# Causal mask for the self-attention row maxima moved from an extra TensorE matmul to a fused VectorE add-and-reduce

A Trainium2 kernel in raw Bass, reviewed for correctness before it was run.

## The reference

~~~python
import numpy as np
import jax
import jax.numpy as jnp
def _softmax(x, axis=-1):
    return jax.nn.softmax(x, axis=axis)
def _gelu(x):
    return jax.nn.gelu(x, approximate=True)
def _silu(x):
    return jax.nn.silu(x)
def _sigmoid(x):
    return jax.nn.sigmoid(x)
def _layernorm(x, axis=-1, eps=1e-05):
    m = jnp.mean(x, axis=axis, keepdims=True)
    v = jnp.var(x, axis=axis, keepdims=True)
    return (x - m) / jnp.sqrt(v + eps)
def _scatter_add(tgt, idx, src, axis=0):
    return tgt.at[idx].add(src)
def _segment_sum(src, seg, n):
    return jax.ops.segment_sum(src, seg, n)
kernel_name = 'mk_xattn_ffn_d1_seqx_r4_787368'
def setup_inputs(seed: int=0):
    np.random.seed(seed)
    _w = jnp.asarray
    def _rec_inputs():
        import jax
        import jax.numpy as jnp
        _rk = jax.random.key(seed)
        x = 7.22e-05 + 1 * jax.random.normal(jax.random.fold_in(_rk, 1), (8, 512, 256), jnp.float32)
        _lenS = 512 - jax.random.randint(jax.random.fold_in(_rk, 7), (8,), 0, max(1, 512 // 4) + 1, jnp.int32)
        _lenS2 = 1601 - jax.random.randint(jax.random.fold_in(_rk, 8), (8,), 0, max(1, 1601 // 4) + 1, jnp.int32)
        _ctx_1024P = jax.random.normal(jax.random.fold_in(_rk, 11), (8, 16, 256), jnp.float32)
        _ctx_1024c = jax.random.dirichlet(jax.random.fold_in(_rk, 511), 0.3 * jnp.ones((16,), jnp.float32), (8, 1601))
        _ctx_1024t = jnp.einsum('bsk,bkd->bsd', _ctx_1024c, _ctx_1024P)
        _ctx_1024t = _ctx_1024t * jax.lax.rsqrt(jnp.mean(jnp.square(_ctx_1024t)) + 1e-12) * 0.953939
        ctx_1024 = 4.13588e-05 + 0.999923 * (_ctx_1024t + 0.3 * jax.random.normal(jax.random.fold_in(_rk, 611), (8, 1601, 256), jnp.float32))
        return (x, ctx_1024)
    x, ctx_1024 = _rec_inputs()
    def _L0_xattn_setup():
        import jax, jax.numpy as jnp
        import numpy as np
        DIM = 256
        HEADS = 16
        HEAD_DIM = DIM // HEADS
        key = jax.random.key(seed)
        ks = jax.random.split(key, 11)
        B, Sq, Skv = (4, 512, 512)
        s = 1.0 / np.sqrt(DIM)
        return {'query': jax.random.normal(ks[0], (B, Sq, DIM), jnp.float32), 'key': jax.random.normal(ks[1], (B, Skv, DIM), jnp.float32), 'value': jax.random.normal(ks[2], (B, Skv, DIM), jnp.float32), 'Wq': jax.random.normal(ks[3], (DIM, DIM), jnp.float32) * s, 'bq': jnp.zeros((DIM,), jnp.float32), 'Wk': jax.random.normal(ks[4], (DIM, DIM), jnp.float32) * s, 'bk': jnp.zeros((DIM,), jnp.float32), 'Wv': jax.random.normal(ks[5], (DIM, DIM), jnp.float32) * s, 'bv': jnp.zeros((DIM,), jnp.float32), 'Wo': jax.random.normal(ks[6], (DIM, DIM), jnp.float32) * s, 'bo': jnp.zeros((DIM,), jnp.float32)}
    _L0_xattn_all = _L0_xattn_setup()
    _L0_xattn_in = {k: v for k, v in _L0_xattn_all.items() if k in ('Wq', 'bq', 'Wk', 'bk', 'Wv', 'bv', 'Wo', 'bo')}
    del _L0_xattn_all
    def _L0_ffn_setup():
        import jax, jax.numpy as jnp
        import numpy as np
        EMBED = 256
        HEADS = 16
        HEAD_DIM = EMBED // HEADS
        NUM_EXPERTS = 8
        TOP_K = 2
        HIDDEN = (int(2 * (4 * EMBED) / 3) + 63) // 64 * 64
        SEQ = 512
        BATCH = 2
        ROPE_BASE = 10000.0
        EPS = 1e-06
        def _rope_tables(seq_len, dim):
            inv_freq = 1.0 / ROPE_BASE ** (np.arange(0, dim, 2, dtype=np.float32) / dim)
            t = np.arange(seq_len, dtype=np.float32)
            freqs = np.einsum('i,j->ij', t, inv_freq)
            emb = np.concatenate([freqs, freqs], axis=-1)
            return (jnp.asarray(np.cos(emb)), jnp.asarray(np.sin(emb)))
        def _rotate_half(x):
            x1, x2 = jnp.split(x, 2, axis=-1)
            return jnp.concatenate([-x2, x1], axis=-1)
        def _rmsnorm(x, w):
            return x * jax.lax.rsqrt(jnp.mean(x * x, axis=-1, keepdims=True) + EPS) * w
        def _attention(x, wq, wk, wv, wo):
            B, S, _ = x.shape
            q = (x @ wq).reshape(B, S, HEADS, HEAD_DIM).transpose(0, 2, 1, 3)
            k = (x @ wk).reshape(B, S, HEADS, HEAD_DIM).transpose(0, 2, 1, 3)
            v = (x @ wv).reshape(B, S, HEADS, HEAD_DIM).transpose(0, 2, 1, 3)
            cos, sin = _rope_tables(S, HEAD_DIM)
            cos = cos[None, None]
            sin = sin[None, None]
            q = q * cos + _rotate_half(q) * sin
            k = k * cos + _rotate_half(k) * sin
            scale = HEAD_DIM ** (-0.5)
            scores = jnp.einsum('bhqd,bhkd->bhqk', q, k) * scale
            causal = jnp.triu(jnp.ones((S, S), bool), k=1)
            scores = jnp.where(causal, -jnp.inf, scores)
            attn = jax.nn.softmax(scores, axis=-1)
            out = jnp.einsum('bhqk,bhkd->bhqd', attn, v)
            out = out.transpose(0, 2, 1, 3).reshape(B, S, EMBED)
            return out @ wo
        def _moe(x, w_router, wg, wu, wd):
            B, S, E = x.shape
            xf = x.reshape(-1, E)
            logits = xf @ w_router
            probs = jax.nn.softmax(logits, axis=-1)
            topw, topi = jax.lax.top_k(probs, TOP_K)
            topw = topw / jnp.sum(topw, axis=-1, keepdims=True)
            combine = jnp.sum(jax.nn.one_hot(topi, NUM_EXPERTS, dtype=xf.dtype) * topw[..., None], axis=1)
            g = jax.nn.silu(jnp.einsum('td,xdh->txh', xf, wg))
            u = jnp.einsum('td,xdh->txh', xf, wu)
            eo = jnp.einsum('txh,xhd->txd', g * u, wd)
            out = jnp.einsum('txd,tx->td', eo, combine)
            return out.reshape(B, S, E)
        key = jax.random.key(seed)
        ks = jax.random.split(key, 12)
        s = 0.02
        return {'x': jax.random.normal(ks[0], (BATCH, SEQ, EMBED), jnp.float32), 'wq': jax.random.normal(ks[1], (EMBED, EMBED), jnp.float32) * s, 'wk': jax.random.normal(ks[2], (EMBED, EMBED), jnp.float32) * s, 'wv': jax.random.normal(ks[3], (EMBED, EMBED), jnp.float32) * s, 'wo': jax.random.normal(ks[4], (EMBED, EMBED), jnp.float32) * s, 'w_router': jax.random.normal(ks[5], (EMBED, NUM_EXPERTS), jnp.float32) * s, 'wg': jax.random.normal(ks[6], (NUM_EXPERTS, EMBED, HIDDEN), jnp.float32) * s, 'wu': jax.random.normal(ks[7], (NUM_EXPERTS, EMBED, HIDDEN), jnp.float32) * s, 'wd': jax.random.normal(ks[8], (NUM_EXPERTS, HIDDEN, EMBED), jnp.float32) * s, 'g1': jnp.ones((EMBED,), jnp.float32), 'g2': jnp.ones((EMBED,), jnp.float32)}
    _L0_ffn_all = _L0_ffn_setup()
    _L0_ffn_in = {k: v for k, v in _L0_ffn_all.items() if k in ('wq', 'wk', 'wv', 'wo', 'w_router', 'wg', 'wu', 'wd', 'g1', 'g2')}
    del _L0_ffn_all
    return {'x': x, 'ctx_1024': ctx_1024, 'L0_xattn_Wq': _L0_xattn_in['Wq'], 'L0_xattn_bq': _L0_xattn_in['bq'], 'L0_xattn_Wk': _L0_xattn_in['Wk'], 'L0_xattn_bk': _L0_xattn_in['bk'], 'L0_xattn_Wv': _L0_xattn_in['Wv'], 'L0_xattn_bv': _L0_xattn_in['bv'], 'L0_xattn_Wo': _L0_xattn_in['Wo'], 'L0_xattn_bo': _L0_xattn_in['bo'], 'L0_ffn_wq': _L0_ffn_in['wq'], 'L0_ffn_wk': _L0_ffn_in['wk'], 'L0_ffn_wv': _L0_ffn_in['wv'], 'L0_ffn_wo': _L0_ffn_in['wo'], 'L0_ffn_w_router': _L0_ffn_in['w_router'], 'L0_ffn_wg': _L0_ffn_in['wg'], 'L0_ffn_wu': _L0_ffn_in['wu'], 'L0_ffn_wd': _L0_ffn_in['wd'], 'L0_ffn_g1': _L0_ffn_in['g1'], 'L0_ffn_g2': _L0_ffn_in['g2']}
def reference(x, ctx_1024, L0_xattn_Wq, L0_xattn_bq, L0_xattn_Wk, L0_xattn_bk, L0_xattn_Wv, L0_xattn_bv, L0_xattn_Wo, L0_xattn_bo, L0_ffn_wq, L0_ffn_wk, L0_ffn_wv, L0_ffn_wo, L0_ffn_w_router, L0_ffn_wg, L0_ffn_wu, L0_ffn_wd, L0_ffn_g1, L0_ffn_g2):
    import jax
    import jax.numpy as jnp
    def _L0_xattn_ref(query, key, value, Wq, bq, Wk, bk, Wv, bv, Wo, bo):
        import jax, jax.numpy as jnp
        import numpy as np
        DIM = 256
        HEADS = 16
        HEAD_DIM = DIM // HEADS
        B = query.shape[0]
        scale = HEAD_DIM ** (-0.5)
        q = (query @ Wq.T + bq).reshape(B, -1, HEADS, HEAD_DIM)
        k = (key @ Wk.T + bk).reshape(B, -1, HEADS, HEAD_DIM)
        v = (value @ Wv.T + bv).reshape(B, -1, HEADS, HEAD_DIM)
        scores = jnp.einsum('bqhd,bkhd->bhqk', q, k) * scale
        attn = jax.nn.softmax(scores, axis=-1)
        out = jnp.einsum('bhqk,bkhd->bqhd', attn, v).reshape(B, -1, DIM)
        return out @ Wo.T + bo
    def _L0_ffn_ref(x, wq, wk, wv, wo, w_router, wg, wu, wd, g1, g2):
        import jax, jax.numpy as jnp
        import numpy as np
        EMBED = 256
        HEADS = 16
        HEAD_DIM = EMBED // HEADS
        NUM_EXPERTS = 8
        TOP_K = 2
        HIDDEN = (int(2 * (4 * EMBED) / 3) + 63) // 64 * 64
        SEQ = 512
        BATCH = 2
        ROPE_BASE = 10000.0
        EPS = 1e-06
        def _rope_tables(seq_len, dim):
            inv_freq = 1.0 / ROPE_BASE ** (np.arange(0, dim, 2, dtype=np.float32) / dim)
            t = np.arange(seq_len, dtype=np.float32)
            freqs = np.einsum('i,j->ij', t, inv_freq)
            emb = np.concatenate([freqs, freqs], axis=-1)
            return (jnp.asarray(np.cos(emb)), jnp.asarray(np.sin(emb)))
        def _rotate_half(x):
            x1, x2 = jnp.split(x, 2, axis=-1)
            return jnp.concatenate([-x2, x1], axis=-1)
        def _rmsnorm(x, w):
            return x * jax.lax.rsqrt(jnp.mean(x * x, axis=-1, keepdims=True) + EPS) * w
        def _attention(x, wq, wk, wv, wo):
            B, S, _ = x.shape
            q = (x @ wq).reshape(B, S, HEADS, HEAD_DIM).transpose(0, 2, 1, 3)
            k = (x @ wk).reshape(B, S, HEADS, HEAD_DIM).transpose(0, 2, 1, 3)
            v = (x @ wv).reshape(B, S, HEADS, HEAD_DIM).transpose(0, 2, 1, 3)
            cos, sin = _rope_tables(S, HEAD_DIM)
            cos = cos[None, None]
            sin = sin[None, None]
            q = q * cos + _rotate_half(q) * sin
            k = k * cos + _rotate_half(k) * sin
            scale = HEAD_DIM ** (-0.5)
            scores = jnp.einsum('bhqd,bhkd->bhqk', q, k) * scale
            causal = jnp.triu(jnp.ones((S, S), bool), k=1)
            scores = jnp.where(causal, -jnp.inf, scores)
            attn = jax.nn.softmax(scores, axis=-1)
            out = jnp.einsum('bhqk,bhkd->bhqd', attn, v)
            out = out.transpose(0, 2, 1, 3).reshape(B, S, EMBED)
            return out @ wo
        def _moe(x, w_router, wg, wu, wd):
            B, S, E = x.shape
            xf = x.reshape(-1, E)
            logits = xf @ w_router
            probs = jax.nn.softmax(logits, axis=-1)
            topw, topi = jax.lax.top_k(probs, TOP_K)
            topw = topw / jnp.sum(topw, axis=-1, keepdims=True)
            combine = jnp.sum(jax.nn.one_hot(topi, NUM_EXPERTS, dtype=xf.dtype) * topw[..., None], axis=1)
            g = jax.nn.silu(jnp.einsum('td,xdh->txh', xf, wg))
            u = jnp.einsum('td,xdh->txh', xf, wu)
            eo = jnp.einsum('txh,xhd->txd', g * u, wd)
            out = jnp.einsum('txd,tx->td', eo, combine)
            return out.reshape(B, S, E)
        h = x + _attention(_rmsnorm(x, g1), wq, wk, wv, wo)
        y = h + _moe(_rmsnorm(h, g2), w_router, wg, wu, wd)
        return y
    x = x + _L0_xattn_ref(_layernorm(x, axis=-1), ctx_1024, ctx_1024, L0_xattn_Wq, L0_xattn_bq, L0_xattn_Wk, L0_xattn_bk, L0_xattn_Wv, L0_xattn_bv, L0_xattn_Wo, L0_xattn_bo)
    x = x + _L0_ffn_ref(_layernorm(x, axis=-1), L0_ffn_wq, L0_ffn_wk, L0_ffn_wv, L0_ffn_wo, L0_ffn_w_router, L0_ffn_wg, L0_ffn_wu, L0_ffn_wd, L0_ffn_g1, L0_ffn_g2)
    return x
_drawn_inputs = setup_inputs
def setup_inputs(seed=0):
    import zlib
    import numpy as np
    out = dict(_drawn_inputs(seed))
    spreads = {'L0_xattn_bq': (0.0, 0.413),
     'L0_xattn_bk': (0.0, 0.8),
     'L0_xattn_bv': (0.0, 0.1),
     'L0_xattn_bo': (0.0, 0.1),
     'L0_ffn_g1': (1.0, 0.6),
     'L0_ffn_g2': (1.0, 0.6)}
    factors = {'L0_ffn_wq': 8.0,
     'L0_ffn_wk': 8.0,
     'L0_ffn_w_router': 6.149,
     'L0_ffn_wg': 5.634,
     'L0_ffn_wu': 5.576,
     'L0_ffn_wd': 5.566}
    for name, (base, spread) in spreads.items():
        noise = np.random.default_rng([zlib.crc32(name.encode()), seed]).standard_normal(out[name].shape)
        drawn = base * np.exp(spread * noise) if base else spread * noise
        out[name] = jnp.asarray(drawn.astype(out[name].dtype))
    for name, factor in factors.items():
        out[name] = (out[name] * factor).astype(out[name].dtype)
    return out
~~~

## The kernel before

This version passed the check below.

Parts that the change does not touch are left out, as marked.

~~~python
import concourse.bass as bass
from concourse import mybir
from contextlib import ExitStack
F32 = mybir.dt.float32
BF16 = mybir.dt.bfloat16
I32 = mybir.dt.int32
U32 = mybir.dt.uint32
ALU = mybir.AluOpType
ACT = mybir.ActivationFunctionType
AX = mybir.AxisListType
P = 128
DIM = 256
KC = DIM // P
HEADS = 16
HD = DIM // HEADS
GH = 4
GROUPS = HEADS // GH
GR = GH * HD
SEQ = 512
QT = SEQ // P
CTX = 1601
EXPERTS = 8
SPARE_ROW = 8 * SEQ
HIDDEN = 704
HC = -(-HIDDEN // P)
HLAST = HIDDEN - (HC - 1) * P
HHALF = HIDDEN // 2
SCALE = HD ** -0.5
MASKED = -1e30
LN_EPS = 1e-5
RMS_EPS = 1e-6
K_PARTS = (0, 1, 2, 0, 1, 0)
Q_PARTS = (0, 0, 0, 1, 1, 2)
PAIRS = len(K_PARTS)
SROWS = PAIRS * HD
MROWS = SROWS + 3
VW = 32
class Prog:
    def __init__(self, nc, stack, stage):
        self.nc, self.stack, self.stage, self.sems = nc, stack, stage, []
    def sb(self, name, shape, dt=F32, side="left"):
        return self.stack.enter_context(self.nc.sbuf_tensor(self.stage + name, shape, dt, side=side))
    def ps(self, name, shape, dt=F32):
        return self.stack.enter_context(self.nc.psum_tensor(self.stage + name, shape, dt))
    def sem(self, name):
        self.sems.append(self.stack.enter_context(self.nc.semaphore(self.stage + name)))
# ... lines 47 to 51 left out
def prepare_weights(nc, w, keep):
    with ExitStack() as stack:
# ... lines 54 to 64 left out
        with nc.Block() as block:
# ... lines 66 to 71 left out
            def _(act):
                for n in ("bq", "bk"):
                    for c in range(KC):
                        act.dma_start(keep[n][:, c:c + 1],
                                      w[n].rearrange("(h c d) -> c d h", c=KC, d=HD // KC)[c].unsqueeze(2),
                                      allow_slow_non_contiguous=True).then_inc(small_in, 16)
                act.dma_start(keep["g1"][:, :], w["g1"].rearrange("(c p) -> p c", p=P),
                              allow_slow_non_contiguous=True).then_inc(small_in, 16)
                for n in ("bv", "bo", "g2"):
                    act.dma_start(keep[n][:, :], w[n].partition_broadcast(P)).then_inc(small_in, 16)
# ... lines 82 to 110 left out
            def _(dve):
# ... lines 112 to 124 left out
                dve.wait_ge(consts_in, 16)
                for n in ("ident", "mask_q", "before"):
                    last = nc.vector.tensor_copy(keep[n + "_b"][:, :], keep[n][:, :])
                last.then_inc(turned_kept, 1)
                dve.wait_ge(turned_kept, 1)
        p.clear()
def turns(eng, steps, parts, last=()):
    deep = max(lag for lag, _ in parts)
    for t in range(deep):
        for lag, part in parts:
# ... lines 135 to 146 left out
class Norms:
# ... lines 148 to 167 left out
    def mean_square(self, nc, dve, rows):
# ... lines 169 to 171 left out
        dve.drain()
        return nc.vector.tensor_tensor(self.ms[:, :], self.square[:, :], self.mv2[:, :, 1], ALU.add)
def with_next(eng, batches, N, body, ahead=1):
    def at(b, c):
# ... lines 176 to 181 left out
def project_inputs(nc, ctx_in, x_in, k_parts, v_rows, q_parts, keep, batches, packs):
    chunks = [(o, min(SEQ, CTX - o)) for o in range(0, CTX, SEQ)]
    CHUNKS = len(chunks)
    ITEMS = CHUNKS + 1
    N = 2 * ITEMS
    assert CHUNKS % 2 == 0 and batches % 2 == 0
    class Step:
# ... lines 189 to 197 left out
        def tiles(self):
            return [(t, min(P, self.size - t * P)) for t in range(-(-self.size // P))]
    def steps(eng, body, ahead=1):
        with_next(eng, batches // 2, N, lambda now, later: body(Step(now), later and Step(later)), ahead)
    with ExitStack() as stack:
        p = Prog(nc, stack, "in_")
# ... lines 204 to 230 left out
        SENT = 16 * 3
        VSENT = 16
        with nc.Block() as block:
            @block.sync
            def _(sp):
# ... lines 236 to 239 left out
                def load(st):
# ... lines 241 to 245 left out
                    else:
                        sp.dma_start(rows[st.item][0:st.size, 0, :], src).then_inc(rows_in[st.item], 16)
                def step(st, later):
                    if later and st.tokens:
                        sp.wait_ge(norm_ready, st.row + 1)
                        load(later)
                    elif later:
                        sp.wait_ge(turned, st.n + 1)
                        load(later)
                    if not st.tokens:
                        sp.wait_ge(v_ready, st.chunk + 2)
                        dst = v_rows[st.row, st.start:st.start + st.size, :]
# ... lines 258 to 264 left out
                    for a in range(3):
                        sp.dma_start(dst[st.row, a, :, st.start:st.start + st.size]
                                     .rearrange("(c p) n -> p c n", p=P),
                                     parts[st.item][a][:, :, 0:st.size]).then_inc(sent[st.item], 16)
                def step_and_packs(st, later):
                    step(st, later)
                    if later is None and not st.tokens:
                        if st.item == 0:
                            for item in range(CHUNKS):
# ... lines 274 to 284 left out
            def _(pe):
                pe.sem_inc(k_done, 2)
                def turn(st):
# ... lines 288 to 297 left out
                    last.then_inc(turned, 1)
                def step(st, later):
                    if later:
                        turn(later)
                    pe.wait_ge(xT_ready, st.n + 3)
                    pe.wait_ge(high_ready, st.n + 1)
# ... lines 304 to 320 left out
            def _(dve):
# ... lines 322 to 340 left out
                def take_v(st):
                    dve.wait_ge(v_done, st.chunk + 1)
                    dve.wait_ge(v_sent[st.item % 2], (st.row * (CHUNKS // 2) + st.item // 2 + 1) * VSENT)
                    for t, m in st.tiles():
                        last = nc.vector.tensor_tensor(vb[st.item % 2][0:m, t, :], ps_v[0:m, t, :], keep["bv"][0:m, :],
                                                       ALU.add)
                    last.then_inc(v_ready, 1)
                def step(st, later):
                    if later:
                        copy(later)
                    dve.wait_ge(high_ready, st.n + 2)
                    dve.wait_ge(low_ready, st.n + 1)
                    nc.vector.tensor_tensor(rest[st.par][:, :, 0:st.size], full[st.par][:, :, 0:st.size],
                                            parts[st.item][0][:, :, 0:st.size], ALU.subtract).then_inc(rest_ready, 1)
                    if not st.tokens:
                        take_v(st)
                    if st.item == 0:
# ... lines 358 to 363 left out
            def _(act):
                act.sem_inc(high_ready, 1)
                def step(st, later):
                    act.wait_ge(k_done, st.n + 3)
                    act.wait_ge(rest_ready, st.n + 1)
# ... lines 369 to 381 left out
            def _(pool):
                pool.sem_inc(low_ready, 2)
                packs.set_early_ones(pool)
                def step(st, later):
                    mid, low = parts[st.item][1:]
                    pool.wait_ge(rest_ready, st.n + 3)
# ... lines 388 to 394 left out
BUFS = 4
class Unit:
    def __init__(self, i, r):
# ... lines 398 to 402 left out
        self.columns = slice(g * GR, (g + 1) * GR)
        self.odd = r % 2
        self.buf = r % BUFS
    def next(self, d):
        return Unit(self.i, self.r + d)
    def loads(self, bufs):
        return self.i * (4 // bufs) + self.r // bufs + 1
class Packs:
    def __init__(self, nc, stack, q_parts, k_parts, v_rows, kv, causal):
        self.nc, self.kv, self.causal = nc, kv, causal
        self.q_parts, self.k_parts, self.v_rows = q_parts, k_parts, v_rows
        self.p = Prog(nc, stack, "att_self_" if causal else "att_cross_")
        self.vbufs = 4 if causal else 2
        self.kp, self.qp = [], []
        for _ in range(BUFS if causal else BUFS - 1):
            self.add_pack(self.p)
        self.va = [self.p.sb(f"v_tiles{i}", [P, -(-kv // P), GH, VW]) for i in range(self.vbufs)]
# ... lines 420 to 422 left out
    def add_pack(self, p):
        i = len(self.kp)
        self.kp.append(p.sb(f"k_pack{i}", [P, GH, self.kv], BF16))
        self.qp.append(p.sb(f"q_pack{i}", [P, GH, SEQ], BF16))
    def vbuf(self, v):
        return v.r % self.vbufs
    def set_ones(self, pool, first, end):
        for kp in self.kp[first:end]:
            self.nc.gpsimd.memset(kp[SROWS:MROWS, :, :], 1.0).then_inc(self.ones_set, 1)
    def set_early_ones(self, pool):
        early = len(self.kp)
        self.set_ones(pool, 0, early)
        pool.wait_ge(self.ones_set, early)
# ... lines 436 to 439 left out
    def load_kq(self, eng, v):
        for r in range(PAIRS):
            eng.dma_start(self.kp[v.buf][r * HD:(r + 1) * HD, :, :],
                         self.k_parts[v.batch, K_PARTS[r], :, :].rearrange("(d h) n -> d h n", d=HD)[:, v.heads, :],
                         max_dma_last_dim=self.kv * 2).then_inc(self.kq_in[v.buf], 16)
            eng.dma_start(self.qp[v.buf][r * HD:(r + 1) * HD, :, :],
                         self.q_parts[v.batch, Q_PARTS[r], :, :].rearrange("(d h) n -> d h n", d=HD)[:, v.heads, :],
                         max_dma_last_dim=SEQ * 2).then_inc(self.kq_in[v.buf], 16)
    def load_v(self, eng, v):
        for j in range(GH):
            src = self.v_rows[v.batch, :, v.columns.start + j * HD:v.columns.start + (j + 1) * HD]
            if self.kv >= P:
                eng.dma_start(self.va[self.vbuf(v)][:, 0:self.kv // P, j, 0:HD],
                             src[0:self.kv // P * P, :].rearrange("(t p) v -> p t v", p=P))\
                  .then_inc(self.v_in[self.vbuf(v)], 16)
            if self.kv % P:
                eng.dma_start(self.va[self.vbuf(v)][0:self.kv % P, self.kv // P, j, 0:HD], src[self.kv // P * P:self.kv, :])\
                  .then_inc(self.v_in[self.vbuf(v)], 16)
def attention(nc, packs, out_rows, kv, causal, keep, units, beside=None):
    tiles = [(t, min(P, kv - t * P)) for t in range(-(-kv // P))]
    NT = len(tiles)
    STEPS = NT * GH
    RING = 8
    LAG = 5
    VBUFS = packs.vbufs
    if causal:
        pieces = [(j, q, 0, 0, (q + 1) * P) for j in range(GH) for q in range(QT)]
        PIECES = 1
    else:
        PIECES = 4
        span = -(-kv // PIECES)
        starts = [min(i * (kv // PIECES), kv - span) for i in range(PIECES)]
        pieces = [(j, q, i, starts[i], span) for j in range(GH) for q in range(QT) for i in range(PIECES)]
    SBUFS = 4
    NP = len(pieces)
    SLOTS = NP + 1
    TAIL = 15
    KT = 3 if causal else 6
    step_of = [STEPS - TAIL + (k - NP) * STEPS / NP for k in range(NP)]
    EARLY = sum(s < 0 for s in step_of)
    assert EARLY > KT and (units - 4) % 4 == 0
    with ExitStack() as stack:
        p = Prog(nc, stack, packs.p.stage)
        late = BUFS - len(packs.kp)
        for _ in range(late):
            packs.add_pack(p)
        kp, qp, va = packs.kp, packs.qp, packs.va
        pr = p.sb("probs", [P, RING, SEQ])
        nmax = [p.sb(f"neg_max{i}", [P, GH * QT, PIECES]) for i in range(2)]
        nm = p.sb("neg_max_merged", [P, GH * QT])
        nm_rest = p.sb("neg_max_rest", [P, GH * QT])
        nm_parts = p.sb("neg_max_parts", [P, P // (GH * QT), GH * QT], BF16)
        nm_rows = p.sb("neg_max_rows", [3 * GH * QT, P], BF16)
        ob = [p.sb(f"out_buf{i}", [P, SEQ]) for i in range(2)]
        ps_s = [p.ps(f"ps_s{i}", [P, SEQ]) for i in range(SBUFS)]
        ps_st = [p.ps(f"ps_st{i}", [P, SEQ]) for i in range(3)]
        ps_o = p.ps("ps_o", [P, SEQ])
        ones_set, kq_in, v_in = packs.ones_set, packs.kq_in, packs.v_in
        m_rows_in = p.sem("m_rows_in")
        st_done = p.sem("st_done")
        exp_done = p.sem("exp_done")
        cut_done = p.sem("cut_done")
        pv_done = p.sem("pv_done")
        s_done = p.sem("s_done")
        s_read = p.sem("s_read")
        m_merged = p.sem("m_merged")
        m_step = p.sem("m_step")
        m_split = p.sem("m_split")
        m_read = p.sem("m_read")
        pool_turn = p.sem("pool_turn")
        o_read = p.sem("o_read")
        o_sent = [p.sem(f"o_sent{i}") for i in range(2)]
        KQ = 16 * 2 * PAIRS
        VLOADS = 16 * GH * ((1 if kv >= P else 0) + (1 if kv % P else 0))
        bank_of_step = [s % 3 for s in range(STEPS - 1)] + [1]
        assert STEPS % 3 == 1
        def bank_age(s):
            return next(d for d in range(1, 6) if bank_of_step[(s - d) % STEPS] == bank_of_step[s])
        def turn(v, k):
            return v.n * SLOTS + (k + (k >= KT) - 1)
        def bank_of(v, k):
            return (v.r * SLOTS + k + (k >= KT) - 1) % SBUFS
        def bank_of_max(v, last):
            return ((v.r + 1) * SLOTS - 1 + (0 if last else KT)) % SBUFS
        def in_order(u, after):
            out = []
            if after >= 1:
                out += [(step_of[k], "piece", u.next(1), k) for k in range(EARLY, NP)]
                out.append((step_of[NP - 1], "split", u.next(1), 0))
                if after >= 2:
                    out += [(step_of[k] + STEPS, "piece", u.next(2), k) for k in range(KT)]
                out.append((step_of[KT] + STEPS, "turn", u.next(1), int(after < 2)))
                if after >= 2:
                    out += [(step_of[k] + STEPS, "piece", u.next(2), k) for k in range(KT, EARLY)]
            return out
        def before_all():
            u0 = Unit(0, 0)
            out = [(0, "piece0", u0, k) for k in range(NP)] + [(0, "split", u0, 0)]
            out += [(0, "piece", u0.next(1), k) for k in range(KT)] + [(0, "turn", u0, 0)]
            return out + [(0, "piece", u0.next(1), k) for k in range(KT, EARLY)]
        with nc.Block() as block:
            @block.sync
            def _(sp):
                def send_out(v):
                    sp.wait_ge(o_read, v.n + 2)
                    sp.dma_start(out_rows[v.n, :, :], ob[v.odd][:, :]).then_inc(o_sent[v.odd], 16)
                def next_values(u, after, before):
                    if after >= VBUFS - 1:
                        if before:
                            sp.wait_ge(pv_done, u.n * STEPS + RING)
                        packs.load_v(sp, u.next(VBUFS - 1))
                def unit(u, after, before=True):
                    if not causal:
                        next_values(u, after, before)
                    if after >= 3:
                        if before:
                            sp.wait_ge(st_done, u.n * STEPS + RING)
                        packs.load_kq(sp, u.next(3))
                    if causal:
                        next_values(u, after, before)
                    if before:
                        send_out(u.next(-1))
                for k in range(2):
                    sp.sem_inc(o_sent[k], 16)
                for r in range(1, 3):
                    packs.load_kq(sp, Unit(0, r))
                for r in range(VBUFS - 1):
                    packs.load_v(sp, Unit(0, r))
                unit(Unit(0, 0), units - 1, False)
                for i in range(units // 4 - 1):
                    for r in range(1, 5):
                        unit(Unit(i, r), 3)
                for r in range(1, 4):
                    unit(Unit(units // 4 - 1, r), 3 - r)
                send_out(Unit(units // 4 - 1, 3))
                for k in range(2):
                    sp.wait_ge(o_sent[k], 16 * (units // 2 + 1))
            @block.tensor
            def _(pe):
                pe.sem_inc(st_done, RING)
                pe.sem_inc(pv_done, RING)
                def maxima(what, v, k):
                    if what in ("piece", "piece0"):
                        j, q, _, s, w = pieces[k]
                        bank = bank_of(v, k) if what == "piece" else k % SBUFS
                        if k == 0:
                            pe.wait_ge(kq_in[v.buf], v.loads(BUFS) * KQ)
                        if what == "piece" and k == KT + SBUFS - 1:
                            pe.wait_ge(m_read, v.n)
                        else:
                            turned_between = what == "piece" and KT <= k < KT + SBUFS - 1
                            pe.wait_ge(s_read, v.n * NP + (k + 1 + turned_between))
                        mm = nc.tensor.matmul(ps_s[bank][:, 0:w], qp[v.buf][0:SROWS, j, q * P:(q + 1) * P],
                                              kp[v.buf][0:SROWS, j, s:s + w], start=True, stop=not causal)
                        if causal:
                            mm = nc.tensor.matmul(ps_s[bank][:, w - P:w], keep["ident_b"][:, :],
                                                  keep["mask_q_b"][:, :], start=False, stop=True)
                        mm.then_inc(s_done, 1)
                    elif what == "turn":
                        pe.wait_ge(s_read, (v.n + 1) * NP + (1 if k else KT + 1))
                        pe.wait_ge(m_split, v.n + 1)
                        nc.tensor.transpose(ps_s[bank_of_max(v, k)][:, 0:P // 2].bitcast(BF16),
                                            nm_parts[:, :, :].rearrange("p a q -> p (a q)"), keep["ident_b"][:, :])\
                          .then_inc(s_done, 1)
                def scores(u, s):
                    t, j = s // GH, s % GH
                    rows = tiles[t][1]
                    q0 = t * P if causal else 0
                    pe.wait_ge(exp_done, u.n * STEPS + s - bank_age(s) + 4)
                    mm = nc.tensor.matmul(ps_st[bank_of_step[s]][0:rows, q0:SEQ], kp[u.buf][0:MROWS, j, t * P:t * P + rows],
                                          qp[u.buf][0:MROWS, j, q0:SEQ], start=True, stop=True)
                    mm.then_inc(st_done, 1)
                def products(u, t):
                    rows = tiles[t][1]
                    q0 = t * P if causal else 0
                    if t == 0:
                        pe.wait_ge(v_in[packs.vbuf(u)], u.loads(VBUFS) * VLOADS)
                        pe.wait_ge(o_read, u.n + 1)
                    if causal:
                        pe.wait_ge(cut_done, u.n * STEPS + (t + 1) * GH)
                    else:
                        pe.wait_ge(exp_done, u.n * STEPS + t * GH + GH - 1 + 4)
                    for j in range(GH):
                        nc.tensor.matmul(ps_o[j * VW:(j + 1) * VW, q0:SEQ],
                                         va[packs.vbuf(u)][0:rows, t, j, :],
                                         pr[0:rows, (u.odd * STEPS + t * GH + j) % RING, q0:SEQ],
                                         start=(t == 0), stop=(t == NT - 1)).then_inc(pv_done, 1)
                def unit(u, after, before=True):
                    todo = in_order(u, after)
                    pe.wait_ge(m_rows_in, (u.n + 1) * 16 + 1)
                    for s in range(STEPS):
                        scores(u, s)
                        while todo and todo[0][0] < s + 0.5:
                            maxima(*todo.pop(0)[1:])
                        if s % GH == GH - 1:
                            if s >= GH:
                                products(u, s // GH - 1)
                            elif before:
                                products(u.next(-1), NT - 1)
                        while todo and (todo[0][0] < s + 1 or s == STEPS - 1):
                            maxima(*todo.pop(0)[1:])
                for event in before_all():
                    maxima(*event[1:])
                pe.wait_ge(ones_set, BUFS + 2 * VBUFS + 1)
                unit(Unit(0, 0), units - 1, False)
                for i in range(units // 4 - 1):
                    for r in range(1, 5):
                        unit(Unit(i, r), 3)
                for r in range(1, 4):
                    unit(Unit(units // 4 - 1, r), 3 - r)
                products(Unit(units // 4 - 1, 3), NT - 1)
            @block.vector
            def _(dve):
                dve.sem_inc(s_read, SBUFS)
                if beside and beside[0]:
                    beside[0](dve)
                def maxima(what, v, k):
                    if what == "split" and PIECES > 1:
                        dve.wait_ge(s_read, (v.n + 1) * NP + SBUFS)
                        nc.vector.tensor_reduce(nm[:, :], nmax[v.odd][:, :, :], AX.X, ALU.min).then_inc(m_merged, 1)
                    if what not in ("piece", "piece0"):
                        return
                    j, q, i, _, w = pieces[k]
                    at, bank = (turn(v, k), bank_of(v, k)) if what == "piece" else (k, k % SBUFS)
                    dve.wait_ge(s_done, at + 1)
                    nc.vector.tensor_reduce(nmax[v.odd][:, j * QT + q, i:i + 1], ps_s[bank][:, 0:w], AX.X, ALU.max,
                                            negate=True).then_inc(s_read, 1)
                def unit(u, after):
                    for event in in_order(u, after):
                        maxima(*event[1:])
                for event in before_all():
                    maxima(*event[1:])
                unit(Unit(0, 0), units - 1)
                for i in range(units // 4 - 1):
                    for r in range(1, 5):
                        unit(Unit(i, r), 3)
                for r in range(1, 4):
                    unit(Unit(units // 4 - 1, r), 3 - r)
            @block.gpsimd
            def _(pool):
                nc.gpsimd.memset(nm_parts[:, 3:, :], 0.0).then_inc(ones_set, 1)
                pool.wait_ge(ones_set, BUFS - late + 2 * VBUFS + 1)
                packs.set_ones(pool, BUFS - late, BUFS)
                pool.wait_ge(ones_set, BUFS + 2 * VBUFS + 1)
                LINKS = 3
                def split(v):
                    done = [0]
                    def link(ins):
                        done[0] += 1
                        ins.then_inc(m_step, 1)
                        pool.wait_ge(m_step, v.n * LINKS + done[0])
                    if PIECES > 1:
                        pool.wait_ge(m_merged, v.n + 1)
                        full = nm[:, :]
                    else:
                        pool.wait_ge(s_read, (v.n + 1) * NP + SBUFS)
                        full = nmax[v.odd][:, :, 0]
                    pool.sem_inc(pool_turn, 1)
                    link(nc.gpsimd.tensor_copy(nm_parts[:, 0, :], full))
                    link(nc.gpsimd.tensor_tensor(nm_rest[:, :], full, nm_parts[:, 0, :], ALU.subtract))
                    pool.sem_inc(pool_turn, 1)
                    link(nc.gpsimd.tensor_copy(nm_parts[:, 1, :], nm_rest[:, :]))
                    nc.gpsimd.tensor_tensor(nm_parts[:, 2, :], nm_rest[:, :], nm_parts[:, 1, :], ALU.subtract)\
                      .then_inc(m_split, 1)
                def cut_later(u, s):
                    q0 = s // GH * P
                    pool.wait_ge(exp_done, u.n * STEPS + s + 4)
                    pool.sem_inc(pool_turn, 1)
                    diagonal = pr[:, (u.odd * STEPS + s) % RING, q0:q0 + P]
                    nc.gpsimd.affine_select(out=diagonal, in_=diagonal, pattern=[[1, P]], base=0, channel_multiplier=-1,
                                            compare_op=ALU.is_ge, fill=0.0).then_inc(cut_done, 1)
                def unit(u, after):
# ... lines 712 to 715 left out
                    if beside:
                        beside[1](pool, u.i + u.r // 4, u.r % 4)
                if causal:
                    split(Unit(0, 0))
                    unit(Unit(0, 0), units - 1)
# ... lines 721 to 730 left out
            def _(act):
# ... lines 732 to 735 left out
                def exponential(u, s):
                    t = s // GH
                    rows = tiles[t][1]
                    q0 = t * P if causal else 0
                    act.wait_ge(st_done, u.n * STEPS + s + 1 + RING)
                    act.wait_ge(pv_done, u.n * STEPS + s + 1)
                    nc.scalar.activation(pr[0:rows, (u.odd * STEPS + s) % RING, q0:SEQ],
                                         ps_st[bank_of_step[s]][0:rows, q0:SEQ], ACT.Exp).then_inc(exp_done, 1)
                def copy_max(v, last):
                    act.wait_ge(s_done, (v.n + 1) * SLOTS + (0 if last else KT))
                    act.wait_ge(m_rows_in, v.n * 16 + 1)
                    nc.scalar.copy(nm_rows[:, :], ps_s[bank_of_max(v, last)][0:3 * GH * QT, 0:P // 2]
                                   .bitcast(BF16)).then_inc(m_read, 1)
                def send_max(v):
                    act.wait_ge(m_read, v.n + 1)
                    act.dma_start(qp[v.buf][SROWS:MROWS, :, :].rearrange("a j n -> a (j n)"), nm_rows[:, :])\
                       .then_inc(m_rows_in, 16)
                def take_out(u):
                    act.wait_ge(pv_done, (u.n + 1) * STEPS + RING)
                    act.wait_ge(o_sent[u.odd], u.loads(2) * 16)
                    nc.scalar.copy(ob[u.odd][:, :], ps_o[:, :]).then_inc(o_read, 1)
                def unit(u, after, before=True):
                    turned_at = [int(e[0]) for e in in_order(u, after) if e[1] == "turn"]
                    for s in range(STEPS):
                        if s == LAG and before:
                            take_out(u.next(-1))
                        exponential(u, s)
                        if turned_at and s == min(turned_at[0], STEPS - 1):
                            copy_max(u.next(1), after < 2)
                        if turned_at and s == min(turned_at[0] + 1, STEPS - 1):
                            send_max(u.next(1))
                copy_max(Unit(0, 0), False)
                send_max(Unit(0, 0))
                unit(Unit(0, 0), units - 1, False)
                for i in range(units // 4 - 1):
                    for r in range(1, 5):
# ... lines 772 to 807 left out
ATT_LOADS = 16 * 2 * KC
def project_self(nc, x_in, out_rows, inverse, x1_rows, h0_rows, q_parts, k_parts, v_rows, keep, batches, packs):
    with ExitStack() as stack:
# ... lines 811 to 860 left out
        SENT = 16 * 3
        with nc.Block() as block:
# ... lines 863 to 946 left out
            def _(dve):
# ... lines 948 to 953 left out
                def residual(b):
# ... lines 955 to 958 left out
                    dve.wait_ge(h0_ready, b + 1)
                    nc.vector.tensor_tensor(x1[:, :, :], ps_o[:, :, :], xb[:, :, :], ALU.add).then_inc(x1_ready, 1)
                    dve.drain()
                    norm.moments(nc, dve, x1).then_inc(mv_ready, 1)
# ... lines 963 to 1046 left out
            def _(pool):
# ... lines 1048 to 1050 left out
                def add_bias(b):
                    pool.wait_ge(x_came, (b + 1) * 16)
                    pool.wait_ge(x1_ready, b + 1)
                    for t in range(QT):
                        last = nc.gpsimd.tensor_tensor(xb[:, t, :], x[:, t, :], keep["bo"][:, :], ALU.add)
                    last.then_inc(xb_ready, 1)
                def add_rotated(w, b):
                    pool.wait_ge(rope_read, b * 2 + w + 3)
                    pool.wait_ge(rest_ready[w], b + 1)
                    nc.gpsimd.tensor_tensor(full[w][:, :, :], t1[w][:, :, :], t2[w][:, :, :], ALU.add)\
                      .then_inc(full_ready[w], 1)
                def low(w, b):
# ... lines 1063 to 1068 left out
def unrolled(steps, parts):
    deep = max(lag for lag, _ in parts)
    for t in range(steps + deep):
        for lag, part in parts:
            if 0 <= t - lag < steps:
                part(t - lag)
def finish_self(nc, out_rows, x1_rows, h0_rows, y_rows, hn_rows, keep, batches):
# ... lines 1076 to 1078 left out
    with ExitStack() as stack:
# ... lines 1080 to 1121 left out
        with nc.Block() as block:
# ... lines 1123 to 1150 left out
            def _(pe):
                def spread(b):
# ... lines 1153 to 1157 left out
                    for c in range(KC):
                        rows = pick[:, b * KC + c, :, :].rearrange("p d h -> p (d h)")
                        last = nc.tensor.matmul(ps_i[:, c, :], rows, inv[:, :], start=True, stop=True)
                    last.then_inc(spread_done, 1)
                def out_product(b):
# ... lines 1163 to 1190 left out
            def _(dve):
# ... lines 1192 to 1202 left out
                def residual(b):
                    dve.wait_ge(o_done, b + 1)
                    dve.wait_ge(rows_in[b % 2], (b // 2 + 1) * 32)
                    nc.vector.tensor_tensor(h0[b % 2][:, :, :], ps_o[:, :, :], h0[b % 2][:, :, :], ALU.add)\
                      .then_inc(h_ready, 1)
                def mean_square(b):
# ... lines 1209 to 1243 left out
            def _(pool):
                def add(b):
                    pool.wait_ge(h_ready, b + 1)
                    if b >= 2:
                        pool.wait_ge(y_sent[b % 2], b // 2 * 16)
                    nc.gpsimd.tensor_tensor(y[b % 2][:, :, :], x1[b % 2][:, :, :], h0[b % 2][:, :, :], ALU.add)\
                      .then_inc(y_ready, 1)
                def weigh(b):
# ... lines 1252 to 1257 left out
                    last.then_inc(hn_ready, 1)
                unrolled(batches, ((0, add), (0, weigh)))
        p.clear()
def route(nc, wd, sums, keep, tokens):
    T = tokens // P
    E = EXPERTS
    TILES = 2 * T + E
    C = 4
    CHUNKS = 2 * T // C
    logits, expert = keep["logits"], keep["tile_expert"]
    with ExitStack() as stack:
# ... lines 1269 to 1317 left out
        with nc.Block() as block:
            @block.vector
            def _(dve):
# ... lines 1321 to 1323 left out
                def reduce(out, a, op):
                    nc.vector.tensor_reduce(out, a, AX.X, op)
                    dve.drain()
                nc.vector.memset(ones[:, :], 1.0)
                reduce(row[:, :], logits[:, :, :], ALU.max)
                nc.vector.tensor_tensor(work[:, :, :], logits[:, :, :], over_e(row[:, :]), ALU.subtract)\
                  .then_inc(shifted, 1)
                dve.wait_ge(exp_ready, 1)
                reduce(row[:, :], probs[:, :, :], ALU.add)
                nc.vector.reciprocal(left[:, :], row[:, :])
                dve.drain()
                tt(probs[:, :, :], probs[:, :, :], over_e(left[:, :]), ALU.mult)
                for k, pick in enumerate((first, second)):
                    reduce(top[k][:, :], probs[:, :, :], ALU.max)
                    tt(work[:, :, :], probs[:, :, :], over_e(top[k][:, :]), ALU.is_equal)
                    tt(work[:, :, :], work[:, :, :], left_of, ALU.mult)
                    reduce(left[:, :], work[:, :, :], ALU.max)
                    tt(pick[:, :, :], over_e(left[:, :]), left_of, ALU.is_equal)
                    if k == 0:
# ... lines 1343 to 1426 left out
            def _(sp):
# ... lines 1428 to 1430 left out
                CH = -(-HHALF // P)
# ... lines 1432 to 1461 left out
def experts(nc, hn_rows, sums, out, keep, tiles, tokens):
    HALVES = 2
    CH = -(-HHALF // P)
    CW = [min(P, HHALF - c * P) for c in range(CH)]
    with ExitStack() as stack:
# ... lines 1467 to 1515 left out
        with nc.Block() as block:
# ... lines 1517 to 1526 left out
            def _(pool):
                pool.sem_inc(turned, 2)
                pool.sem_inc(added, 2)
                def gather(t):
# ... lines 1531 to 1535 left out
                    pool.indirect_dma_start(out=rows[t.par][:, :], out_offset=None, in_=hn_rows,
                                            in_offset=bass.IndirectOffsetOnAxis(ap=source[t.par][:, 0:1], axis=0))\
                        .then_inc(rows_in[t.par], 16)
                def add_up(t, first=False):
                    if not first:
                        pool.wait_ge(sent[1 - t.par], (t.i + (t.r + 1) // 2) * 16)
# ... lines 1542 to 1684 left out
CONSTANTS = (("ident", P), ("mask_q", P), ("before", P), ("cos_q", SEQ), ("sin_q", SEQ),
# ... lines 1686 to 1688 left out
def shape_constants():
# ... lines 1690 to 1698 left out
    out = {
# ... lines 1700 to 1703 left out
        "iota_left": np.tile(EXPERTS - e, (P, 1)),
        "iota_tile": np.tile(np.arange(96, dtype=np.float32), (P, 1)),
        "iota_count": np.tile(np.arange(64, dtype=np.float32) * P, (P, 1)),
        "iota_lane": np.tile(i.astype(np.float32), (P, 1)),
        "token": (np.arange(32)[None, :] * P + i[:, None] + 1).astype(np.float32),
        "spare_row": (SPARE_ROW + i[:, None]).astype(np.float32),
        "lt8": np.tile((e[None, :] < e[:, None]).astype(np.float32).reshape(1, -1), (P, 1)),
# ... lines 1711 to 1724 left out
KEEP_SHAPES = {"WqT": 0, "WkT": 0, "WvT": 0, "WoT": 0, "wq": 0, "wk": 0, "wv": 0, "wo": 0}
def build(nc, a, out, batches=8):
    units = batches * GROUPS
    dram = lambda name, shape, dt=F32: nc.dram_tensor(name, shape, dt, kind="Internal").ap()
# ... lines 1729 to 1779 left out
WEIGHTS = {n: f"L0_xattn_{n}" for n in ("Wq", "bq", "Wk", "bk", "Wv", "bv", "Wo", "bo")}
WEIGHTS.update({n: f"L0_ffn_{n}" for n in ("wq", "wk", "wv", "wo", "w_router", "wg", "wu", "wd", "g1", "g2")})
def kernel(**inputs):
# ... lines 1783 to 1792 left out
    for n, v in data.items():
        arrays[f"in_{n}_dram"] = v
        args[n] = nc.dram_tensor(f"in_{n}_dram", v.shape, _mybir.dt.from_np(v.dtype), kind="ExternalInput").ap()
    out = nc.dram_tensor("out_dram", data["x"].shape, _mybir.dt.from_np(x.dtype), kind="ExternalOutput").ap()
# ... lines 1797 to 1800 left out
~~~

## The change

In causal attention the row maxima need the mask on the diagonal block. Instead of adding it in PSUM with an identity matmul per piece, the VectorE adds it while it reduces. A tile `later` holds zeros followed by the 128-wide mask, and its last `w` columns line up with any piece of width `w`. One `tensor_tensor_reduce` with scale -1 and a minimum gives the negated maximum, which saves 16 TensorE matmuls per unit.

~~~diff
--- before.py
+++ after.py
@@ -490,8 +490,11 @@
         nm_rest = p.sb("neg_max_rest", [P, GH * QT])
         nm_parts = p.sb("neg_max_parts", [P, P // (GH * QT), GH * QT], BF16)
         nm_rows = p.sb("neg_max_rows", [3 * GH * QT, P], BF16)
         ob = [p.sb(f"out_buf{i}", [P, SEQ]) for i in range(2)]
+        if causal:
+            later = p.sb("later_keys", [P, SEQ])
+            unused = p.sb("unused", [P, SEQ], BF16)
         ps_s = [p.ps(f"ps_s{i}", [P, SEQ]) for i in range(SBUFS)]
         ps_st = [p.ps(f"ps_st{i}", [P, SEQ]) for i in range(3)]
         ps_o = p.ps("ps_o", [P, SEQ])
         ones_set, kq_in, v_in = packs.ones_set, packs.kq_in, packs.v_in
@@ -589,12 +592,9 @@
                         else:
                             turned_between = what == "piece" and KT <= k < KT + SBUFS - 1
                             pe.wait_ge(s_read, v.n * NP + (k + 1 + turned_between))
                         mm = nc.tensor.matmul(ps_s[bank][:, 0:w], qp[v.buf][0:SROWS, j, q * P:(q + 1) * P],
-                                              kp[v.buf][0:SROWS, j, s:s + w], start=True, stop=not causal)
-                        if causal:
-                            mm = nc.tensor.matmul(ps_s[bank][:, w - P:w], keep["ident_b"][:, :],
-                                                  keep["mask_q_b"][:, :], start=False, stop=True)
+                                              kp[v.buf][0:SROWS, j, s:s + w], start=True, stop=True)
                         mm.then_inc(s_done, 1)
                     elif what == "turn":
                         pe.wait_ge(s_read, (v.n + 1) * NP + (1 if k else KT + 1))
                         pe.wait_ge(m_split, v.n + 1)
@@ -652,8 +652,11 @@
             def _(dve):
                 dve.sem_inc(s_read, SBUFS)
                 if beside and beside[0]:
                     beside[0](dve)
+                if causal:
+                    nc.vector.memset(later[:, 0:SEQ - P], 0.0)
+                    nc.vector.tensor_copy(later[:, SEQ - P:SEQ], keep["mask_q"])
                 def maxima(what, v, k):
                     if what == "split" and PIECES > 1:
                         dve.wait_ge(s_read, (v.n + 1) * NP + SBUFS)
                         nc.vector.tensor_reduce(nm[:, :], nmax[v.odd][:, :, :], AX.X, ALU.min).then_inc(m_merged, 1)
@@ -661,10 +664,14 @@
                         return
                     j, q, i, _, w = pieces[k]
                     at, bank = (turn(v, k), bank_of(v, k)) if what == "piece" else (k, k % SBUFS)
                     dve.wait_ge(s_done, at + 1)
-                    nc.vector.tensor_reduce(nmax[v.odd][:, j * QT + q, i:i + 1], ps_s[bank][:, 0:w], AX.X, ALU.max,
-                                            negate=True).then_inc(s_read, 1)
+                    to = nmax[v.odd][:, j * QT + q, i:i + 1]
+                    if causal:
+                        nc.vector.tensor_tensor_reduce(unused[:, 0:w], ps_s[bank][:, 0:w], later[:, SEQ - w:SEQ],
+                                                       -1.0, 3.0e38, ALU.add, ALU.min, to).then_inc(s_read, 1)
+                    else:
+                        nc.vector.tensor_reduce(to, ps_s[bank][:, 0:w], AX.X, ALU.max, negate=True).then_inc(s_read, 1)
                 def unit(u, after):
                     for event in in_order(u, after):
                         maxima(*event[1:])
                 for event in before_all():
~~~

## The check

The check is the build for the chip, then a run in the instruction-level simulator with its race detector on. The run must end, and the outputs must be finite and agree with the reference within bounds. The ways it can end:

A. it passes
B. a data race: two accesses to the same memory (SBUF, PSUM or DRAM) that nothing orders, a PSUM bank conflict among them
C. a semaphore race: a wait that different increments can meet, or an increment or clear that is not ordered with a wait and can change what the wait sees
D. deadlock or hang: instructions wait on each other for ever, whether the build finds the cycle, the simulator stops, or the run times out
E. NaN or inf turns up in an output or on the way
F. wrong values: finite, but they differ from the reference by more than the check allows
G. a read of memory that was never written or still holds another tile's data, or an access out of bounds
H. the build refuses the kernel: no space, an operand or instruction that the hardware rules do not allow, or a check of the builder such as low-precision accumulation
I. the chip stops the program with an error

## The review, before the run

**Set-up of `later`, the least trusted place.** VectorE writes `later[:, 0:SEQ - P]` with `memset` and `later[:, SEQ - P:SEQ]` with `tensor_copy`. The same engine reads it in `maxima`. Neither write carries a `then_inc`, and no `dve.drain()` follows.

The only thing between them and the first `tensor_tensor_reduce` is `dve.wait_ge(s_done, at + 1)`, with `at` = 0. That increment comes from TensorE's piece 0, which waits only on `kq_in` and on `s_read >= 1`. The latter is met by `dve.sem_inc(s_read, SBUFS)`, which stands before the `memset`. So the wait is no evidence that the copy has landed.

Piece 0 has q = 0 and w = 128, so it reads `later[:, 384:512]`, exactly what the instruction just before it wrote. Piece 1 (w = 256) also reads 128 columns of the `memset`.

The Trainium skill's VectorE page says the flush between VectorE instructions does not make a same-engine read-after-write safe without a semaphore. The rest of the kernel follows that rule:
- `mean_square` has `dve.drain()` between producer and consumer.
- `residual` in `project_self` drains before `norm.moments`.
- `reduce` in `route` drains.
- `prepare_weights` waits on its own `turned_kept`.
- The "split" branch waits on `s_read`, which VectorE itself increments.

Here that step is missing.

**`unused`.** Every piece writes `unused[:, 0:w]`. PE's `s_read` waits order a piece only after the one three or four earlier (`SBUFS` = 4), so neighbouring pieces are two VectorE writes with no semaphore between them. Nothing reads the tile, so values are safe, but a strict detector may object here too.

**PSUM banks.** `ps_s[bank]` is written by one matmul with `start=True, stop=True`, then read after `s_done`. Its next writer waits on `s_read`, or on `m_read` after a turn. The order is unchanged and safe.

**Semaphore counts.** Each causal piece still gives one `s_done` and one `s_read`. NP = 16, SLOTS = 17, `turn` and `bank_of` are untouched. Safe.

**`nmax`.** GpSimd's split waits for `s_read >= (v.n + 1) * NP + SBUFS`, and the increment sits on the instruction that writes `to`. Safe.

**Indices.** w = (q + 1) * 128, so `later[:, SEQ - w:SEQ]` has w - 128 zeros and then the mask. That matches the removed write to `ps_s[bank][:, w - P:w]`. `mask_q` keeps its orientation, since the identity product returned it unchanged.

**Numerics.** -(s + mask) under a minimum, seeded with 3e38, is the negated maximum. A masked entry becomes about 1e30, finite in fp32 and bf16. `to` is fp32. Even a maximum rounded to bf16 only shifts the softmax evenly.

**Operand rules.** One input is in PSUM and one in SBUF, which is allowed. All start at partition 0. The bf16 output goes to SBUF, not PSUM.

**`keep["mask_q"]` without `[:, :]`.** It would be refused if it were a bare handle that the builder does not convert. `CONSTANTS` lists widths, and `consts_in` reaches 16 before all three constants are copied. That suggests one packed load with views, so the operand is probably an access pattern.

**Space.** The additions are 2 KiB plus 1 KiB per partition. Causal packs, `probs` and outputs come to roughly 62 KiB, below the cross stage's need. Safe unless hidden tiles are large.

**Deadlock.** No new wait exists.

Chances: A 11%, B 71%, C 1%, D 1%, E 2%, F 3%, G 2%, H 8%, I 1%.

Forecast: B

## The result

The version failed with a data race.

~~~text
RaceCondition: Single-core race (core 0)
READ(att_self_later_keys) without proper synchronization with prior op WRITE(att_self_later_keys) which is DVE instruction #2597, but this READ is only synchronized with DVE instructions through #2595.
Prior Instruction I-26776 : DVE TensorCopy out=[dt.float32@att_self_later_keys_set+384:[[512, 128], [1, 128]]] in=[dt.float32@top_keep_constants_set+128:[[2825, 128], [1, 128]]] 
Current Instruction I-26778 : DVE TENSOR_TENSOR_REDUCE_ADD_MIN wait:S[att_self_s_done]>=1 out=[dt.bfloat16@att_self_unused_set:[[512, 128], [1, 128]], dt.float32@att_self_neg_max0_set:[[16, 128], [1, 1]]] in=[dt.float32@att_self_ps_s0_set:[[512, 128], [1, 128]], dt.float32@att_self_later_keys_set+384:[[512, 128], [1, 128]], 300000000000000000000000000000000000000, -1] isa_opcode=174 verify=True op_name=TENSOR_TENSOR_REDUCE_ADD_MIN rd1_en=True subdim=0 shape=CustomDveShape.TTSS imm2=0.0 row=1 perf_max=0 stateful=False 
~~~

## The repair

A later version passed the same check. Against the failing version:

~~~diff
--- before.py
+++ after.py
@@ -486,20 +486,20 @@
         kp, qp, va = packs.kp, packs.qp, packs.va
         pr = p.sb("probs", [P, RING, SEQ])
         nmax = [p.sb(f"neg_max{i}", [P, GH * QT, PIECES]) for i in range(2)]
         nm = p.sb("neg_max_merged", [P, GH * QT])
         nm_rest = p.sb("neg_max_rest", [P, GH * QT])
         nm_parts = p.sb("neg_max_parts", [P, P // (GH * QT), GH * QT], BF16)
         nm_rows = p.sb("neg_max_rows", [3 * GH * QT, P], BF16)
         ob = [p.sb(f"out_buf{i}", [P, SEQ]) for i in range(2)]
         if causal:
+            later_set = p.sem("later_set")
             later = p.sb("later_keys", [P, SEQ])
-            unused = p.sb("unused", [P, SEQ], BF16)
         ps_s = [p.ps(f"ps_s{i}", [P, SEQ]) for i in range(SBUFS)]
         ps_st = [p.ps(f"ps_st{i}", [P, SEQ]) for i in range(3)]
         ps_o = p.ps("ps_o", [P, SEQ])
         ones_set, kq_in, v_in = packs.ones_set, packs.kq_in, packs.v_in
         m_rows_in = p.sem("m_rows_in")
         st_done = p.sem("st_done")
         exp_done = p.sem("exp_done")
         cut_done = p.sem("cut_done")
         pv_done = p.sem("pv_done")
@@ -648,32 +648,33 @@
                 for r in range(1, 4):
                     unit(Unit(units // 4 - 1, r), 3 - r)
                 products(Unit(units // 4 - 1, 3), NT - 1)
             @block.vector
             def _(dve):
                 dve.sem_inc(s_read, SBUFS)
                 if beside and beside[0]:
                     beside[0](dve)
                 if causal:
-                    nc.vector.memset(later[:, 0:SEQ - P], 0.0)
-                    nc.vector.tensor_copy(later[:, SEQ - P:SEQ], keep["mask_q"])
+                    nc.vector.memset(later[:, 0:SEQ - P], 0.0).then_inc(later_set, 1)
+                    nc.vector.tensor_copy(later[:, SEQ - P:SEQ], keep["mask_q"]).then_inc(later_set, 1)
+                    dve.wait_ge(later_set, 2)
                 def maxima(what, v, k):
                     if what == "split" and PIECES > 1:
                         dve.wait_ge(s_read, (v.n + 1) * NP + SBUFS)
                         nc.vector.tensor_reduce(nm[:, :], nmax[v.odd][:, :, :], AX.X, ALU.min).then_inc(m_merged, 1)
                     if what not in ("piece", "piece0"):
                         return
                     j, q, i, _, w = pieces[k]
                     at, bank = (turn(v, k), bank_of(v, k)) if what == "piece" else (k, k % SBUFS)
                     dve.wait_ge(s_done, at + 1)
                     to = nmax[v.odd][:, j * QT + q, i:i + 1]
                     if causal:
-                        nc.vector.tensor_tensor_reduce(unused[:, 0:w], ps_s[bank][:, 0:w], later[:, SEQ - w:SEQ],
+                        nc.vector.tensor_tensor_reduce(ps_s[bank][:, 0:w], ps_s[bank][:, 0:w], later[:, SEQ - w:SEQ],
                                                        -1.0, 3.0e38, ALU.add, ALU.min, to).then_inc(s_read, 1)
                     else:
                         nc.vector.tensor_reduce(to, ps_s[bank][:, 0:w], AX.X, ALU.max, negate=True).then_inc(s_read, 1)
                 def unit(u, after):
                     for event in in_order(u, after):
                         maxima(*event[1:])
                 for event in before_all():
                     maxima(*event[1:])
                 unit(Unit(0, 0), units - 1)
~~~

## Which parts matter

Each of these was run through the same check:

- only the part of the repair at lines 670 to 670 (from `nc.vector.tensor_tensor_reduce(unused[:, 0:w], ps_s[bank][:, 0:w], lat`) of the failing version: failed with a data race, as before
- the repair without its part at lines 657 to 658 (from `nc.vector.memset(later[:, 0:SEQ - P], 0.0)`) of the failing version: failed with a data race, as before

## Why

**The fault.** Two VectorE instructions build `later` and nothing marks their completion:

- `nc.vector.memset(later[:, 0:SEQ - P], 0.0)`
- `nc.vector.tensor_copy(later[:, SEQ - P:SEQ], keep["mask_q"])`

The next VectorE work is the first piece of `before_all()`, "piece0" with k = 0. There j = 0, q = 0, w = 128 and `at` = 0, so it waits `s_done` >= 1 and reads `later[:, 384:512]`. That is the range the copy wrote. The message matches on every point: `wait:S[att_self_s_done]>=1`, `att_self_later_keys_set+384`, 128 columns, and the prior write is the `TensorCopy`.

**Why the wait does not order it.** `s_done` reaches 1 when TensorE finishes its matmul for piece 0. That matmul waits on `kq_in` and on `s_read >= v.n * NP + (k + 1 + turned_between)`, which is 0 + 1 = 1. The value is met by `dve.sem_inc(s_read, SBUFS)`, which comes before both writes in VectorE's code. The chain through TensorE therefore leads back to a point before `later` was set. The tool's numbers agree for the copy: the write is #2597 and the read is synchronised only through #2595. VectorE's program order does not count as completion for the detector.

**What the repair does.** It adds the semaphore `later_set`, puts `.then_inc(later_set, 1)` on each write, and adds `dve.wait_ge(later_set, 2)`. The sum 1 + 1 = 2 can be reached only when both writes are complete. `later` is never written again in the lines shown, so one wait covers every piece of every unit. This is a cure: the reads now really follow the writes.

**What the runs of parts decide.** The repair without its part at lines 657 to 658 still fails with a data race, so the increments and the wait are needed. The part at line 670 alone, which sends the elementwise result to `ps_s[bank][:, 0:w]` instead of `unused`, also still fails with a data race. By the code, that line leaves the reported read and write as they were.

**What is not settled.** No run shows the semaphore added while `unused` stays. Neighbouring pieces wrote `unused[:, 0:w]` with no semaphore between them: the matmul for "piece0" k waits for `s_read` >= k + 1 with 4 credited at the start, so it is ordered only behind pieces up to k - 4. Whether the detector would have reported these write-after-write pairs next is not run.

The replacement needs no such judgement. The bank's next writer, a later matmul, a turn's transpose among them, waits on `s_read` or on `m_read`, and `s_read` is incremented by the very instruction that now writes the bank. It also saves the 1 KiB per partition of `unused`.

The messages of the two partial runs are not printed, so it is inferred, not shown, that they name the same read. What instruction #2595 was is not shown either.

## On a chip

It could do harm on a chip: the Trainium skill's VectorE page reports stale reads measured on trn2 when a VectorE instruction reads what the one just before it wrote with no semaphore between, the per-instruction flush notwithstanding. Here the first piece of the first self-attention unit could read stale mask columns, and its wait on `s_done` may or may not leave enough time to hide that. Later pieces have another VectorE instruction in between, which removed the effect in the cases that page measured; none of this was run on a chip.

## The review in hindsight

The review was right in letter and cause. The deciding step was to follow the only wait back to its origin: "The latter is met by `dve.sem_inc(s_read, SBUFS)`, which stands before the `memset`." That showed the `s_done` wait proves nothing about `later`. The review then worked out that piece 0 reads `later[:, 384:512]`, the exact range in the message, and set this against the kernel's own habit of draining or waiting between dependent VectorE instructions.

Its remark that a strict detector "may object here too" about `unused` stays open. The run with only line 670 changed shows that `unused` was not needed for the failure, but no run tests it by itself. Its inference that `keep["mask_q"]` is an access pattern into one packed tile is borne out by the `top_keep_constants_set+128` operand in the message.

## What to carry to other kernels

When a change adds a constant tile set up on the same engine that reads it, look for a semaphore that the set-up instructions themselves increment and the reader's engine waits on, or for an explicit drain between them. Program order on VectorE is not enough. A wait that already stands before the reader can count only if its chain of increments starts no earlier than the completion of the set-up: trace it back, and treat credits given in advance, such as an initial `sem_inc`, as proving nothing. If the tile is written again later, check that write against the reads before and after it as well.
